# A change to a kernel

A Trainium2 kernel in raw Bass. Each change is traced through the code before it is run; then its result is given, and at the end why.

## The inputs

The reference program's inputs, by name, type and shape:

~~~text
x: float32 [6250, 64]
src: int32 [100000]
dst: int32 [100000]
edge_attr_32: float32 [100000, 32]
edge_type_2: int32 [100000]
L0_gnn_relation_emb: float32 [2, 64]
L0_gnn_att_w: float32 [128, 1]
L0_gnn_att_b: float32 [1]
L0_gnn_W_w: float32 [64, 64]
L0_gnn_W_b: float32 [64]
L1_gnn_ew1: float32 [160, 64]
L1_gnn_eb1: float32 [64]
L1_gnn_ew2: float32 [64, 64]
L1_gnn_eb2: float32 [64]
L1_gnn_nw1: float32 [128, 64]
L1_gnn_nb1: float32 [64]
L1_gnn_nw2: float32 [64, 64]
L1_gnn_nb2: float32 [64]
~~~

## The kernel

This version passes the check below. Parts that the changes do not touch are left out, as marked.

~~~python
import concourse.bass as bass
from concourse import mybir
from contextlib import ExitStack
f32 = mybir.dt.float32
i32 = mybir.dt.int32
bf16 = mybir.dt.bfloat16
f16 = mybir.dt.float16
ALU = mybir.AluOpType
ACT = mybir.ActivationFunctionType
AX = mybir.AxisListType
N = 6250
E = 100000
D = 64
A = 32
P = 128
HI = -(-N // P)
# ... lines 17 to 21 left out
NB = HI + 1
# ... lines 23 to 28 left out
R = D + A + META
# ... lines 30 to 45 left out
KE = 3
QG = 4
GR = KE * P
NSG = -(-E // (QG * GR))
NG = -(-E // GR)
GP = NSG * QG
SGE = QG * GR
LAST = E - (NSG - 1) * SGE
S = 4
SC = S * P
BG = 8
NT = GP // BG
CAP = 672
CAP_LAST = 640
# ... lines 60 to 64 left out
XW = 3 * D + 2
RW = S * XW
AR = 3 * A + 3
HW = 3 * D + 1
HS = 196
NW = 32
LAG_X = 12
RB = 8
TB = 5
QUADS = (HI - 1) // QG
TILES_F = HI * TB
# ... lines 76 to 95 left out
    for sg in range(SG_BOUND[c], SG_BOUND[c + 1]):
        SG_AT[C7 * c + LEAD + (sg - SG_BOUND[c]) * C7 // (SG_BOUND[c + 1] - SG_BOUND[c])].append(sg)
GROUPS_AT = [[j for sg in sgs for j in range(sg * QG, min(sg * QG + QG, NG))] for sgs in SG_AT]
# ... lines 99 to 103 left out
def general_path(nc, psum, sem, sems, x, src, dst, attr, etype, rel, att_w, att_b, WT, W_b,
# ... lines 105 to 111 left out
    with ctx:
        def sb(name, shape, dt=f32):
            return ctx.enter_context(nc.sbuf_tensor("g_" + name, shape, dt))
        def merged(ap):
            return ap.rearrange("p a b -> p (a b)")
# ... lines 117 to 121 left out
        attr_in = [sb(f"attr_in{s}", [P, TG, A]) for s in range(2)]
# ... lines 123 to 131 left out
        before = sb("before", [P, NB])
# ... lines 133 to 142 left out
        base = sb("base", [P, NB])
# ... lines 144 to 157 left out
        ident = sb("ident", [P, P])
        hot_all = sb("hot_all", [P, 2, TG * P])
        hot = [hot_all[:, s, :].rearrange("p (t e) -> p t e", e=P) for s in range(2)]
        both = [sb(f"both{s}", [P, TG, 2 * D]) for s in range(2)]
        zeros = sb("zeros", [P, 512], bf16)
        zero_rec = sb("zero_rec", [P, 1, R])
# ... lines 164 to 266 left out
        w_copied = sem("w_copied")
# ... lines 268 to 279 left out
        at = {}
# ... lines 281 to 291 left out
        def vector(dve):
            def chain(semaphore, start=0):
                n = [0]
                def step(ins):
                    n[0] += 1
                    ins.then_inc(semaphore, 1)
                    dve.wait_ge(semaphore, start + n[0])
# ... lines 299 to 397 left out
            def hot_matrix(s, key, k=0):
                shape = [P, TG - k, P]
# ... lines 400 to 598 left out
        def gpsimd(pool):
# ... lines 600 to 603 left out
            pool.iota(iota_b[:, :], [[1, NB]], base=0, channel_multiplier=0,
                      allow_small_or_imprecise_dtypes=True).then_inc(memset_done, 1)
            pool.memset(ones[:, :], 1.0).then_inc(memset_done, 1)
            pool.iota(iota_lo[:, :], [[1, P]], base=1, channel_multiplier=0,
                      allow_small_or_imprecise_dtypes=True).then_inc(memset_done, 1)
# ... lines 609 to 1010 left out
def bass_gnn_two_layers(nc, x, src, dst, attr, etype, rel, att_w, att_b, WT, W_b,
                        ew1, eb1, ew2, eb2, nw1, nb1, nw2, nb2, out):
    ctx = ExitStack()
    with ctx:
        pool_of = {}
        def sem(name):
            return ctx.enter_context(nc.semaphore(name))
# ... lines 1018 to 1024 left out
        def merged(ap):
            return ap.rearrange("p a b -> p (a b)")
        def upper(ap):
            return ap.bitcast(bf16).rearrange("p (n two) -> p n two", two=2)[:, :, 1]
        psum = ctx.enter_context(nc.psum_tensor("psum", [P, 8, 512], f32))
        general = general_path(nc, psum, general_sem, general_sems, x, src, dst, attr, etype, rel, att_w, att_b, WT, W_b,
                               ew1, eb1, ew2, eb2, nw1, nb1, nw2, nb2, out)
# ... lines 1032 to 1037 stand in the diff
        def sb(name, shape, dt=f32, to=ctx):
            return to.enter_context(nc.sbuf_tensor(name, shape, dt))
        ident = sb("ident", [P, P])
        ident_b = sb("ident_b", [P, P], bf16)
# ... lines 1042 to 1054 stand in the diff
        flag_f = sb("flag_f", [P, 1])
        slow_i = sb("slow_i", [P, 1], i32)
        win_row = sb("win_row", [1, NSG, QG], i32)
        dest = sb("dest", [P, GP], i32)
# ... lines 1059 to 1074 left out
        var = [sb(f"var{s}", [P, C7]) for s in range(2)]
        power = sb("power", [P, C7])
# ... lines 1077 to 1098 stand in the diff
        same_12 = sb("same_12", [P, GP], f16, by_row)
        next_to = sb("next_to", [P, NB], to=by_row)
        pick = sb("pick", [P, 2 * HI - 1], f16, by_row)
        src_r = sb("src_r", [NSG, SGE], i32, by_row)
        dst_r = sb("dst_r", [NSG, SGE], i32, by_row)
# ... lines 1104 to 1114 left out
        count_i = sb("count_i", [HI, GP], i32, by_row)
        count_j = sb("count_j", [HI, GP], i32, by_row)
        chunks_f = sb("chunks_f", [NB, GP], to=by_row)
        upto = sb("upto", [NB, GP], to=by_row)
# ... lines 1119 to 1132 stand in the diff
        xs = sb("xs", [P, HI, D])
        x1 = sb("x1", [P, HI, W])
# ... lines 1135 to 1141 left out
        sums = ExitStack()
# ... lines 1143 to 1173 left out
        stage_u = [stage[s][:, :, :].bitcast(bf16).rearrange("p q (n two) -> p q n two", two=2)[:, :, :, 1] for s in range(3)]
        rest_u = [rest_a[s][:, :, :].bitcast(bf16).rearrange("p q (n two) -> p q n two", two=2)[:, :, :, 1] for s in range(2)]
# ... lines 1176 to 1192 left out
        zero_set = sem("zero_set")
        zeroed0 = sem("zeroed0")
        zeroed1 = sem("zeroed1")
        xst_pad = sem("xst_pad")
        xst_in = sems("xst_in", 3)
        xst_split = sem("xst_split")
# ... lines 1199 to 1205 stand in the diff
        hi_T = sem("hi_T")
        cols_T = sem("cols_T")
        cols_copied = sem("cols_copied")
        h_built = sem("h_built")
        counted = sem("counted")
        win_T = sem("win_T")
        based = sem("based")
# ... lines 1213 to 1219 stand in the diff
        def fast_sems(name, n):
            return [fast_sem(f"{name}{k}") for k in range(n)]
        prior_done = fast_sem("prior_done")
        prior_copied = fast_sem("prior_copied")
        prod_ready = fast_sem("prod_ready")
        prod_halved = fast_sem("prod_halved")
# ... lines 1226 to 1240 stand in the diff
        at_copied = fast_sem("at_copied")
        at_stored = fast_sems("at_stored", 2)
        dst_b_in = fast_sems("dst_b_in", 2)
        b_ready = fast_sem("b_ready")
        x_done = fast_sem("x_done")
# ... lines 1246 to 1280 left out
        w_copied = fast_sem("w_copied")
# ... lines 1282 to 1318 left out
        at = {}
# ... lines 1320 to 1332 left out
        def attr_landed(sg):
            return attr_count[1] if sg == NSG - 1 else attr_count[0][sg]
# ... lines 1335 to 1349 stand in the diff
                    dve.wait_ge(prior_copied, t + 1)
                    if t:
                        dve.wait_ge(place_summed, t)
                    dve.tensor_tensor(prod[:, :, :, :], H[:, :, :, g], prior[t % 2][:, :, :].unsqueeze(2).to_broadcast([P, HI, KE, BG]),
                                      ALU.mult).then_inc(prod_ready, 1)
# ... lines 1355 to 1358 left out
                elif k == 2:
# ... lines 1360 to 1362 left out
                    dve.tensor_reduce(place_f[:, :, :], prod[:, 0:HI - HI // 2, :, :].rearrange("p b k g -> p k g b"), AX.X, ALU.add).then_inc(place_summed, 1)
                elif k == 3:
                    dve.wait_ge(place_summed, t + 1)
                    shape = [P, BG, KE, 2]
# ... lines 1367 to 1391 stand in the diff
                    if sg >= 3:
                        dve.wait_ge(at_done, 4 * sg - 8)
                    dve.tensor_tensor(abuf[s][:, :, :, 2 * A:3 * A], rest_a[sg % 2][:, :, :].rearrange("p q (k c) -> p q k c", k=KE),
                                      rest_u[sg % 2].rearrange("p q (k c) -> p q k c", k=KE), ALU.subtract).then_inc(attr_split, 1)
            def route_matrices(m):
                dve.wait_ge(place_ready, (2 * m + 1) // BG + 1)
                if m >= 3:
                    dve.wait_ge(at_done, 2 * m - 4)
                shape = [P, 2 * KE, SC // 2, 2]
                dve.tensor_tensor(M[m % 3][:, :, :].rearrange("p k (c two) -> p k c two", two=2),
                                  slot_no[:, :].rearrange("p (c two) -> p c two", two=2).unsqueeze(1).to_broadcast(shape),
                                  place[:, 2 * m:2 * m + 2, :, :].rearrange("p g k two -> p (g k) two").unsqueeze(2).to_broadcast(shape),
                                  ALU.is_equal).then_inc(m_ready, 1)
# ... lines 1405 to 1421 stand in the diff
                if q == 3 and i + 1 >= LAG_X and sg + 1 - LAG_X // QG < NSG:
                    node_matrices(sg + 1 - LAG_X // QG)
# ... lines 1424 to 1430 left out
            def one_hot(out, keys, nt):
                shape = [P, nt, P // 2, 2]
# ... lines 1433 to 1435 left out
            def sums_of(b):
                dve.wait_ge(weighed_ready, 2 * b + 2)
                dve.wait_ge(late_set, 2)
                dve.tensor_reduce(acc1[:, b, 0:D], weighed[b % 2][:, :, :].rearrange("p y (a d) -> p d (y a)", d=D), AX.X, ALU.add).then_inc(agg_ready, 1)
            def hot_pairs(b):
# ... lines 1441 to 1443 left out
                one_hot(hot0[b % 2][:, :, :], keyp[b % 3][:, :, :, :].rearrange("p t y two -> p (t y) two"), TB * 2 * S).then_inc(hot0_ready, 1)
# ... lines 1445 to 1471 left out
            for s in range(4):
                dve.tensor_copy(qwin[s][0:3 * A, :, :, :], ec_u.unsqueeze(1).to_broadcast([3 * A, QG, 3, D])).then_inc(qwin_set, 1)
# ... lines 1474 to 1507 left out
            def node_one_hot(sg):
                dve.wait_ge(dst1_in[sg % 2], 16 * (sg // 2 + 1))
                real = min(QG, NG - sg * QG)
# ... lines 1511 to 1559 left out
            def sums1_of(b):
                dve.wait_ge(s1_done, LAST_PIECE[b] + 1)
                dve.tensor_reduce(acc1[:, b, 0:D], psum[:, 6 + b % 2, 0:3 * D].rearrange("p (a d) -> p d a", d=D), AX.X, ALU.add).then_inc(acc_ready, 1)
# ... lines 1563 to 1590 left out
            for c in range(NC + 1):
# ... lines 1592 to 1599 left out
                    at["var1", c] = m[0]
                if c >= 1:
# ... lines 1602 to 1621 stand in the diff
                                        in_=rec[j % RB][:, :], in_offset=None).then_inc(scattered[j % RB], 16)
            for s in range(RB):
# ... lines 1624 to 1666 left out
        def fast_sync(sp, load_attr, zero_tails):
            first_rows = [sp.alloc_register(f"first_row{q}") for q in range(QG)]
            def load_windows(table, rows, done, sg):
                sp.load(first_rows, win_row[0:1, sg, :])
                for q in range(min(QG, NG - sg * QG)):
                    row = sp.snap(first_rows[q], min_val=0, max_val=N - NW)
# ... lines 1673 to 1681 stand in the diff
                sg, q = i // QG, i % QG
                if q == 0 and sg + 2 < NSG:
                    if sg >= 1:
                        sp.wait_ge(at_done, 4 * sg)
                    load_attr(sg + 2)
                if q == 1 and 1 <= sg <= NSG:
# ... lines 1688 to 1698 stand in the diff
                    sp.wait_ge(at_copied, sg * QG + real)
                    sp.dma_start(routed[sg, :, 0:real, :], U[sg % 4][0:AR, 0:real, :]).then_inc(at_stored[sg % 2], 16)
# ... lines 1701 to 1703 left out
            def load_bucket(b):
                if b >= 3:
                    sp.wait_ge(v_done, b - 2)
                sp.dma_start(rbuf[b % 3][:, :, :], rec0[b * CAP:b * CAP + TB * P, :].rearrange("(t p) w -> p t w", p=P)).then_inc(r_in[b % 3], 16)
                if b % QG == 0 and b < HI - 1:
# ... lines 1709 to 1711 left out
                    for c in range(QG):
                        lo = (b + c) * CAP + TB * P
                        sp.dma_start(rrem[k % 2][c * NW:(c + 1) * NW, 0, :], rec0[lo:lo + NW, :]).then_inc(rr_in[k % 2], 16)
# ... lines 1715 to 1718 left out
            def load_routes(sg):
                real = min(QG, NG - sg * QG)
# ... lines 1721 to 1724 left out
                sp.dma_start(U1[sg % 4][3 * A:P, 0:real, :], routed[sg, AR - 1:AR, 0:real, :].to_broadcast([NW, real, SC])).then_inc(dst1_in[sg % 2], 16)
                sp.dma_start(U1[sg % 4][0:3 * A, 0:real, :], routed[sg, 0:3 * A, 0:real, :]).then_inc(routes_in[sg % 4], 16)
# ... lines 1727 to 1753 left out
            for b in range(HI):
                if b >= 2:
                    sp.wait_ge(hT_ready, b - 1)
                sp.dma_start(merged(keyb[b % 2][:, :, :]), keyT[b * TB * S:(b + 1) * TB * S, :].rearrange("r c -> (r c)").unsqueeze(0).to_broadcast([P, TB * SC])).then_inc(keyb_in[b % 2], 16)
                if b % QG == 0 and b < HI - 1:
# ... lines 1759 to 1761 left out
                    lo = (TILES_F + k) * S
                    sp.dma_start(merged(keybr[:, :, :]), keyT[lo:lo + S, :].rearrange("r c -> (r c)").unsqueeze(0).to_broadcast([P, SC])).then_inc(keybr_in, 16)
                if b >= 3:
                    sp.wait_ge(z_added, LAST_PIECE[b - 3] + 1)
                sp.dma_start(r1buf[b % 3][:, :, :], rec1[b * CAP:b * CAP + TB * P, :].rearrange("(t p) w -> p t w", p=P)).then_inc(r1_in[b % 3], 16)
                if b % QG == 0 and b < HI - 1:
                    if k >= 2:
                        sp.wait_ge(z_added, REM_PIECE[k - 2] + 1)
                    for c in range(QG):
                        lo = (b + c) * CAP + TB * P
                        sp.dma_start(r1rem[k % 2][c * NW:(c + 1) * NW, 0, :], rec1[lo:lo + NW, :]).then_inc(r1r_in[k % 2], 16)
# ... lines 1773 to 1781 left out
        def fast_scalar(act):
            act.wait_ge(cols_copied, 3)
            act.wait_ge(consts, C_ALL)
            act.wait_ge(p_step, at["prelude"])
            def copy_prior(t):
                act.wait_ge(prior_done, t + 1)
# ... lines 1788 to 1812 stand in the diff
                    act.wait_ge(at_done, i + 1)
                    if sg >= 4:
                        act.wait_ge(x_done, 4 * sg - 12)
# ... lines 1816 to 1818 left out
                    act.activation(U[sg % 4][:, q, :], psum[:, i % 2, :], ACT.Copy).then_inc(at_copied, 1)
                if i >= LAG_X:
                    j = i - LAG_X
                    act.wait_ge(x_done, j + 1)
                    if j >= RB:
                        act.wait_ge(scattered[j % RB], 16 * (j // RB))
                    act.activation(rec[j % RB][:, :].rearrange("p (b n) -> p b n", b=2), psum[:, 2 + 2 * (j % 2):4 + 2 * (j % 2), 0:2 * XW], ACT.Copy).then_inc(rec_ready, 1)
            def pair_keys(pairs, nt, t):
                act.activation(pairs.rearrange("p t (j y) two -> p (t j) y two", y=2),
                               slot_keys(t).unsqueeze(3).to_broadcast([P, nt * S, 2, 2]), ACT.Copy).then_inc(keyp_ready, 1)
# ... lines 1829 to 1844 left out
            def copy_sums(k):
# ... lines 1846 to 1848 left out
                act.activation(nT[k % 2][:, :], pair(4)[0:W], ACT.Copy).then_inc(n_T1c, 1)
# ... lines 1850 to 1854 left out
            def copy_x1(k):
                act.wait_ge(n_T2, k + 1)
                act.activation(x1T[:, k * CW:(k + 1) * CW], pair(4)[0:W], ACT.Copy).then_inc(n_T2c, 1)
            def round_first(k):
# ... lines 1859 to 1861 left out
                for y, table in enumerate((ptab[:, chunks[k], 0, :], q_out[k % 2][:, :, 0, :])):
                    act.activation(table, pair(6).rearrange("p (h w) -> p h w", w=2 * D)[:, :, y * D:(y + 1) * D], ACT.Copy).then_inc(n_hi, 1)
            def round_second(k):
                for y, table in enumerate((ptab[:, chunks[k], 1, :], q_out[k % 2][:, :, 1, :])):
                    act.wait_ge(n_rest, 2 * k + y + 1)
                    act.activation(table, pq_rest[k % 2][:, :, y * D:(y + 1) * D], ACT.Copy).then_inc(n_mid, 1)
            def node_work(s):
# ... lines 1869 to 1877 left out
                if KEYS_STEP < s <= KEYS_STEP + NC:
                    c = s - KEYS_STEP - 1
                    if c == 0:
                        act.wait_ge(w_step, 2)
                        act.activation(M65[:, :], psum[0:W, 1, 0:D], ACT.Copy).then_inc(w_copied, 1)
                    act.wait_ge(x_lin, c + 1)
                    act.activation(x1T[0:D, c * CW:(c + 1) * CW].rearrange("p (b n) -> p b n", b=2),
                                   psum[0:D, 4 + 2 * (c % 2):6 + 2 * (c % 2), 0:CW // 2], ACT.Copy).then_inc(x_linc, 1)
# ... lines 1886 to 1891 left out
            for s in range(STEPS):
                if 0 <= s - 1 < HI:
                    weigh(s - 1)
                for i, j in enumerate(GROUPS_AT[s]):
# ... lines 1896 to 1900 left out
                    act.activation(row1[j % RB][:, :], psum[:, 2 + j % 2, 0:S * D], ACT.Copy).then_inc(row1_ready, 1)
# ... lines 1902 to 1905 left out
            for i in range(len(PIECES) + 5):
# ... lines 1907 to 1915 left out
                for b in range(HI):
                    if LAST_PIECE[b] == i - 5:
                        act.wait_ge(acc_ready, b + 1)
                        act.activation(acc1[:, b, D:W], psum[:, 6 + b % 2, 3 * D:HW], ACT.Copy).then_inc(cnt_ready, 1)
            act.wait_ge(s1_done, len(PIECES))
            for s in range(2):
                act.activation(hidT[s][D:W, :], x1T[D:W, 0:CW], ACT.Copy).then_inc(ones_set, 1)
            for c in range(NC + 1):
                if c < NC:
# ... lines 1925 to 1927 left out
                    act.activation(nT[c % 2][:, :], pair(0)[0:W], ACT.Copy).then_inc(f_Tc, 1)
# ... lines 1929 to 1932 left out
        def fast_tensor(pe):
            pe.wait_ge(consts, C_ALL)
# ... lines 1935 to 1956 stand in the diff
                for k in range(KE):
                    ins = pe.matmul(psum[:, i % 2, :], abuf[s][:, i % QG, k, :], M[i // 2 % 3][:, i % 2 * KE + k, :],
                                    start=(k == 0), stop=(k == KE - 1))
                ins.then_inc(at_done, 1)
            def rows(j):
                sg, q = j // QG, j % QG
                pe.wait_ge(b_ready, sg + 1)
# ... lines 1964 to 1981 stand in the diff
                if i >= LAG_X:
                    rows(i - LAG_X)
# ... lines 1984 to 1994 left out
            def sum_remainder(b, r):
                k, lo = b // QG, b % QG * NW
# ... lines 1997 to 2070 left out
            for s in range(STEPS):
                groups, parts = GROUPS_AT[s], 2 * (TB + 1)
# ... lines 2073 to 2087 left out
            def values(k):
# ... lines 2089 to 2091 left out
                if t0 < TB:
                    pe.wait_ge(hT_ready, b + 1)
                    for t in range(n):
                        for c in range(S):
                            lo = (t * S + c) * D
# ... lines 2097 to 2099 left out
                else:
                    q = b // QG
                    pe.wait_ge(hTr_ready, q + 1)
                    for r in range(QG):
                        for c in range(S):
                            lo = c * P + r * NW
# ... lines 2106 to 2109 left out
            def sums1_of(k):
# ... lines 2111 to 2123 left out
                if k == LAST_PIECE[b] and b < HI - 1:
                    q, lo = b // QG, b % QG * NW
# ... lines 2126 to 2167 left out
        def _(dve):
            n = [0]
            def step(ins):
                n[0] += 1
                ins.then_inc(p_step, 1)
            def settle():
                dve.wait_ge(p_step, n[0])
            for k in range(KE):
                dve.memset(src_r[64:NSG, :].rearrange("s (n k) -> s n k", k=KE)[:, :, k], (HI + k) * P).then_inc(pads, 1)
            dve.memset(dst_r[64:NSG, :], N - 1).then_inc(pads, 1)
            dve.memset(typ_r[64:NSG, :], 0).then_inc(pads, 1)
# ... lines 2179 to 2191 left out
            for b in range(HI):
                dve.tensor_scalar(merged(H[:, b, :, :]), merged(e_hi[:, :, :]), float(b), None, ALU.is_equal).then_inc(h_built, 1)
# ... lines 2194 to 2198 left out
            dve.wait_ge(consts, C_SMALL)
# ... lines 2200 to 2213 left out
            settle()
            step(dve.tensor_scalar(d_ahead[:, :], d_ahead[:, :], 0.0, None, ALU.is_gt, ALU.add, accum_out=flags[0:NSG, 4:5]))
            step(dve.tensor_scalar(d_lim[:, 1, :], d_lim[:, 3, :], float(NW - 1), None, ALU.is_gt, ALU.add, accum_out=flags[0:NSG, 0:1]))
# ... lines 2217 to 2237 stand in the diff
            settle()
            step(dve.tensor_scalar(count_j[:, :], count_i[:, :], 2, None, ALU.logical_shift_right))
            settle()
            step(dve.tensor_copy(chunks_f[0:HI, :], count_j[:, :]))
            at["chunks"] = n[0]
            settle()
            step(dve.tensor_tensor_scan(upto[:, :], chunks_f[:, :], ones[0:NB, :], 0.0, ALU.add, ALU.mult))
            settle()
            step(dve.tensor_tensor(offs[:, :], upto[:, :], chunks_f[:, :], ALU.subtract))
            at["offs"] = n[0]
# ... lines 2248 to 2256 stand in the diff
            step(dve.tensor_reduce(flag_f[:, :], psum[:, 7, P:P + 5], AX.X, ALU.add))
            at["prelude"] = n[0]
            settle()
# ... lines 2260 to 2268 left out
        def _(sp):
# ... lines 2270 to 2275 left out
            sp.wait_ge(pads, KE + 2)
# ... lines 2277 to 2281 left out
            def load_attr(sg):
                t, done = stage[sg % 3][:, :, :], attr_in[sg % 3]
                if sg < NSG - 1:
                    sp.dma_start(t, attr_v[sg * SGE * A:(sg + 1) * SGE * A].rearrange("(q p n) -> p q n", q=QG, p=P)).then_inc(done, 16)
                else:
                    e, p = sg * SGE, LAST // KE
                    sp.dma_start(t[0:p, 0, :], attr_v[e * A:(e + p * KE) * A].rearrange("(p n) -> p n", p=p)).then_inc(done, 16)
                    sp.dma_start(t[p:p + 1, 0, 0:(LAST - p * KE) * A], attr_v[(e + p * KE) * A:E * A].unsqueeze(0)).then_inc(done, 16)
            for sg in range(2):
                load_attr(sg)
            def zero_tails(rows, zero, width, done):
                whole = (HI - 1) * CAP
                sp.dma_start(rows[0:whole, :].rearrange("(b r) w -> r b w", r=CAP)[LEAST:CAP],
                             zero[:, 0:width].unsqueeze(1).to_broadcast([P, HI - 1, width])).then_inc(done, 16)
# ... lines 2296 to 2303 stand in the diff
                sp.dma_start(t[:, 0:full, 0, :], x[lo:lo + full * P, :].rearrange("(h p) d -> p h d", p=P)).then_inc(done, 16)
                if full < C7:
                    sp.dma_start(t[0:N - lo - full * P, full, 0, :], x[lo + full * P:N, :]).then_inc(done, 16)
            for c in range(3):
                load_nodes(c)
            for c in range(NC):
                sp.wait_ge(xst_packed, c + 1)
# ... lines 2311 to 2316 stand in the diff
            sp.dma_start(rel_b[:, :, :], rel.unsqueeze(0).to_broadcast([P, 2, D])).then_inc(weights_in, 16)
            for w, b, t in ((WT, W_b, W65[:, :]), (ew1[0:D, :], eb1, Eab[:, 0:D]), (ew2, eb2, ew2_65[:, :]),
# ... lines 2319 to 2323 left out
            for k in range(3):
                sp.dma_start(ec[k * A:(k + 1) * A, 0, :], ew1[2 * D:2 * D + A, :]).then_inc(weights_in, 16)
            sp.wait_ge(slow_ready, 1)
            slow = sp.value_load(slow_i[0:1, 0:1], min_val=0, max_val=10 * P)
# ... lines 2328 to 2335 stand in the diff
                    sp.wait_ge(xst_done[c], 16 * len(range(c, NC, 3)))
                enter_general(sp)
                general["sync"](sp)
        @block.gpsimd
        def _(pool):
            n = [0]
            def const(ins):
                n[0] += 1
                ins.then_inc(consts, 1)
            pool.memset(zero_rec[:, :], 0.0).then_inc(zero_set, 1)
# ... lines 2346 to 2358 left out
            const(pool.affine_select(out=next_to[:, :], in_=ones[:, 0:NB], compare_op=ALU.is_equal, fill=0.0, base=-1,
                                     pattern=[[1, NB]], channel_multiplier=-1))
            pool.wait_ge(consts, n[0])
            const(pool.affine_select(out=strict[:, 0:NB], in_=ones[:, 0:NB], compare_op=ALU.is_gt, fill=0.0, base=0,
                                     pattern=[[1, NB]], channel_multiplier=-1))
# ... lines 2364 to 2370 stand in the diff
            const(pool.memset(chunks_f[:, :], 0.0))
            assert n[0] == C_SMALL
            pool.wait_ge(typ_in, 48)
            pool.tensor_copy(typ_b[:, :], typ_r[:, :]).then_inc(p_key, 1)
            pool.wait_ge(p_step, at["key"])
            pool.wait_ge(p_key, 1)
            pool.tensor_tensor(kb_r[:, :], key_r[:, :], typ_b[:, :], ALU.mult).then_inc(p_key, 1)
# ... lines 2378 to 2380 left out
            const(pool.affine_select(out=lower_h[:, :], in_=ones[:, 0:P], compare_op=ALU.is_gt, fill=0.0, base=0,
                                     pattern=[[1, P]], channel_multiplier=-1))
            const(pool.iota(slot_no[:, :], [[1, S], [S, P]], base=1, channel_multiplier=0, allow_small_or_imprecise_dtypes=True))
            const(pool.iota(iota_key[:, :], [[1, P]], base=1, channel_multiplier=0, allow_small_or_imprecise_dtypes=True))
            const(pool.memset(power[:, :], -0.5))
# ... lines 2386 to 2393 stand in the diff
                pool.wait_ge(xst_in[c % 3], XST_LANDED[c])
                pool.tensor_tensor(t[:, :, 1, :], t[:, :, 0, :], u[:, :, 0, :], ALU.subtract).then_inc(xst_split, 1)
# ... lines 2396 to 2405 left out
        def _(act):
            act.wait_ge(dst_in, 48)
            act.activation(dst_f, dst_r[:, :], ACT.Copy).then_inc(dst_cast, 1)
            for c in range(3):
                act.wait_ge(cols_T, c + 1)
                act.activation(e_cols[:, :, :, c].rearrange("p (s q) k -> p k s q", q=QG), row_T[1 + c].rearrange("p k q s -> p k s q"), ACT.Copy).then_inc(cols_copied, 1)
            for c in range(NC):
# ... lines 2413 to 2415 left out
                act.activation(xpk[c % 3][:, :, :, :], xst_u[c % 3], ACT.Copy).then_inc(xst_packed, 1)
# ... lines 2417 to 2424 left out
        def _(pe):
# ... lines 2426 to 2431 left out
            pe.wait_ge(consts, C_IDENT_B)
            pe.wait_ge(p_step, at["hi"])
            columns(0, hi_r, hi_T)
            pe.wait_ge(consts, C_IDENT)
# ... lines 2436 to 2444 left out
            pe.wait_ge(p_step, at["dst"])
            columns(3, do_r, cols_T)
            for q in range(QG):
                ins = pe.transpose(psum[0:1, 0, q * NSG:(q + 1) * NSG], d_lim[:, 2, q:q + 1], ident[0:NSG, 0:NSG])
# ... lines 2449 to 2457 stand in the diff
            slow = pe.value_load(slow_i[0:1, 0:1], min_val=0, max_val=10 * P)
            with pe.If(slow == 0):
# ... lines 2460 to 2481 left out
~~~

## The check

Each version is built for the chip and then run in the instruction-level simulator with its race detector on. The run must end, and the outputs must be finite and agree with the reference within bounds. A version can fail by a data race, a semaphore race, a deadlock, NaN or inf, wrong values, a read of memory that it has not written, or a refusal by the build. The simulator fills memory that was never written with NaN and refuses most reads of bytes that still belong to an earlier tile. The race detector takes semaphore waits and drains, with what follows from them, as order. Queue order serves between TensorE's matmuls and transposes, except in the row-tile case below; on another engine it does not order a compute instruction's write after an earlier compute instruction's read, whatever the distance. It also counts as data races, when nothing orders them, two engines on one PSUM bank and 32-partition quadrant, reads included; two matmuls from different row tiles of one tiling mode into one bank and quadrant; and two Pool instructions in which different Q7 cores both read or both write the same 16 partitions, the cores being counted from each operand's start partition. A wait on an engine's compute instruction covers its earlier compute instructions. Most reads of SBUF or PSUM bytes last written under another tensor's name are refused, padding included.

## Change 1, to the kernel above

~~~diff
--- before.py
+++ after.py
@@ -1032,6 +1032,7 @@
         rec0 = nc.dram_tensor("rec0", (ROWS + SPARE, RW), bf16, kind="Internal").ap()
         rec1 = nc.dram_tensor("rec1", (ROWS + SPARE, S * D), f32, kind="Internal").ap()
         routed = nc.dram_tensor("routed", (NSG, AR, QG, SC), bf16, kind="Internal").ap()
+        base_d = nc.dram_tensor("base_d", (NB * GP,), f16, kind="Internal").ap()
         keyT = nc.dram_tensor("keyT", (9 * P, P), bf16, kind="Internal").ap()
         x_parts = nc.dram_tensor("x_parts", (HI * P, 3, D), bf16, kind="Internal").ap()
         q_parts = nc.dram_tensor("q_parts", (HI * P, 3, D), bf16, kind="Internal").ap()
@@ -1042,13 +1043,11 @@
         ones = sb("ones", [P, GP])
         ones_h = sb("ones_h", [P, P], f16)
         lower_h = sb("lower_h", [P, P], f16)
-        scale_p = sb("scale_p", [P, 1])
         part_i = sb("part_i", [P, 1], i32)
         part_32 = sb("part_32", [P, 1])
         iota_key = sb("iota_key", [P, P], bf16)
         part_no = sb("part_no", [P, 1])
         part_1 = sb("part_1", [P, 1])
-        chunk_4 = sb("chunk_4", [P, 1])
         bound = sb("bound", [P, 5])
         zero_rec = sb("zero_rec", [P, RW], bf16)
         flags = sb("flags", [P, 5])
@@ -1077,22 +1076,25 @@
         rstd = [sb(f"rstd{s}", [P, C7]) for s in range(2)]
         first = ExitStack()
         group_4 = sb("group_4", [P, GP], to=first)
+        base_h = sb("base_h", [NB, GP], f16, first)
+        base_2 = sb("base_2", [NB, GP, 2], f16, first)
+        delta_h = sb("delta_h", [NB, GP], f16, first)
+        row_4 = sb("row_4", [NB, P], f16, first)
         slot_no = sb("slot_no", [P, SC], f16, first)
         strict = sb("strict", [P, 2 * D], to=first)
         moved = sb("moved", [P, 2 * D], to=first)
-        diag_on = sb("diag_on", [P, NB], to=first)
         H = sb("H", [P, HI, KE, GP], f16, first)
         e_cols = sb("e_cols", [P, GP, KE, 3], bf16, first)
         same = sb("same", [P, KE, GP], f16, first)
         stage = [sb(f"stage{s}", [P, QG, KE * A], to=first) for s in range(3)]
         abuf = [sb(f"abuf{s}", [P, QG, KE, P], bf16, first) for s in range(3)]
-        xwin = [sb(f"xwin{s}", [P, QG, XW], bf16, first) for s in range(3)]
-        bd_h = sb("bd_h", [P, GP], f16, first)
         split = ExitStack()
         xst = [sb(f"xst{s}", [P, C7, 3, D], to=split) for s in range(3)]
         xpk = [sb(f"xpk{s}", [P, C7, 3, D], bf16, split) for s in range(3)]
         split.close()
         M = [sb(f"M{s}", [P, 2 * KE, SC], bf16, first) for s in range(3)]
+        xwin = [sb(f"xwin{s}", [P, 3 * D], bf16, first) for s in range(3)]
+        B = [sb(f"B{s}", [P, SC], bf16, first) for s in range(3)]
         U = [sb(f"U{s}", [P, QG, SC], bf16, first) for s in range(4)]
         by_row = ExitStack()
         e_hi = sb("e_hi", [P, KE, GP], f16, by_row)
@@ -1119,14 +1121,12 @@
         offs = sb("offs", [NB, GP], to=by_row)
         over = int_r[0:NB, 0:GP].bitcast(f32)
         by_row.close()
-        diag = sb("diag", [D + NB, NB, GP], f16, first)
+        base_row = sb("base_row", [1, NB, GP], f16, first)
+        cmp = [sb(f"cmp{s}", [NB, BG, P], f16, first) for s in range(2)]
         place = sb("place", [P, GP, KE, 2], f16, first)
         prior = [sb(f"prior{s}", [P, HI, BG], f16, first) for s in range(2)]
         prod = sb("prod", [P, HI, KE, BG], f16, first)
         place_f = sb("place_f", [P, KE, BG], to=first)
-        jump = sb("jump", [P, NB, BG], f16, first)
-        delta_c = [sb(f"delta_c{s}", [P, NB * BG], f16, first) for s in range(2)]
-        jump_f = sb("jump_f", [P, BG], to=first)
         rest_a = [sb(f"rest_a{s}", [P, QG, KE * A], to=first) for s in range(2)]
         rec = [sb(f"rec_row{s}", [P, RW], bf16, first) for s in range(RB)]
         first.close()
@@ -1199,7 +1199,6 @@
         xst_packed = sem("xst_packed")
         xst_done = sems("xst_done", 3)
         dst_cast = sem("dst_cast")
-        win_set = sem("win_set")
         weights_in = sem("weights_in")
         p_step = sem("p_step")
         p_key = sem("p_key")
@@ -1213,7 +1212,8 @@
         flagged = sem("flagged")
         slow_ready = sem("slow_ready")
         left = sem("left")
-        diag_dve = sem("diag_dve")
+        base_out = sem("base_out")
+        base_in = sem("base_in")
         unused = list(pool_of.values())
         def fast_sem(name):
             return unused.pop() if unused else sem("fast_" + name)
@@ -1226,15 +1226,12 @@
         place_summed = fast_sem("place_summed")
         place_ready = fast_sem("place_ready")
         jump_done = fast_sem("jump_done")
-        delta_copied = fast_sem("delta_copied")
-        jump_ready = fast_sem("jump_ready")
-        jump_summed = fast_sem("jump_summed")
+        cmp_ready = fast_sem("cmp_ready")
         dest_ready = fast_sem("dest_ready")
         attr_in = sems("attr_in", 3)
         attr_rest = fast_sem("attr_rest")
         attr_split = fast_sem("attr_split")
         keys_in = fast_sem("keys_in")
-        rest_in = fast_sem("rest_in")
         xwin_in = fast_sems("xwin_in", 3)
         m_ready = fast_sem("m_ready")
         at_done = fast_sem("at_done")
@@ -1335,15 +1332,11 @@
         def enter_general(eng):
             eng.drain().then_inc(left, 1)
             eng.wait_ge(left, 5)
-        C_IDENT_B, C_IDENT, C_SMALL, C_ALL = 2, 5, 17, 29
+        C_IDENT_B, C_IDENT, C_SMALL, C_ALL = 2, 5, 17, 26
         def fast_vector(dve):
             dve.wait_ge(cols_T, 3)
             dve.wait_ge(p_step, at["prelude"])
-            for b in range(NB):
-                dve.tensor_scalar(diag[:, b, :], bd_h[0:D + NB, :], diag_on[0:D + NB, b:b + 1], None, ALU.mult).then_inc(diag_dve, 1)
             dve.wait_ge(consts, C_ALL)
-            for s in range(3):
-                dve.tensor_copy(xwin[s][3 * A:P, :, 3 * D:XW], ident[3 * A:P, 3 * A:3 * A + 2].unsqueeze(1).to_broadcast([NW, QG, 2])).then_inc(win_set, 1)
             def chore(t, k):
                 g = slice(t * BG, (t + 1) * BG)
                 if k == 0:
@@ -1367,25 +1360,21 @@
                     dve.tensor_tensor(place[:, g, :, :], place_f[:, :, :].rearrange("p k g -> p g k").unsqueeze(3).to_broadcast(shape),
                                       same[:, :, g].rearrange("p k g -> p g k").unsqueeze(3).to_broadcast(shape), ALU.add).then_inc(place_ready, 1)
                 elif k == 4:
-                    dve.wait_ge(delta_copied, t + 1)
-                    if t:
-                        dve.wait_ge(jump_summed, t)
-                    dve.scalar_tensor_tensor(merged(jump[:, :, :]), psum[:, 7, 0:NB * BG], chunk_4[:, 0:1], delta_c[t % 2][:, :],
-                                             ALU.is_le, ALU.mult).then_inc(jump_ready, 1)
+                    if t >= 2:
+                        dve.wait_ge(jump_done, t - 1)
+                    shape = [NB, BG, P // 2, 2]
+                    dve.tensor_tensor(cmp[t % 2][:, :, :].rearrange("b g (r two) -> b g r two", two=2),
+                                      row_4[:, :].rearrange("b (r two) -> b r two", two=2).unsqueeze(1).to_broadcast(shape),
+                                      base_2[:, g, :].unsqueeze(2).to_broadcast(shape), ALU.is_ge).then_inc(cmp_ready, 1)
                 elif k == 5:
-                    dve.wait_ge(jump_ready, t + 1)
-                    if t:
-                        dve.wait_ge(dest_ready, t)
-                    dve.tensor_reduce(jump_f[:, :], jump[:, :, :].rearrange("p b g -> p g b"), AX.X, ALU.add).then_inc(jump_summed, 1)
-                elif k == 6:
-                    dve.wait_ge(jump_summed, t + 1)
-                    dve.tensor_scalar(dest[:, g], jump_f[:, :], part_no[:, 0:1], None, ALU.add).then_inc(dest_ready, 1)
+                    dve.wait_ge(jump_done, t + 1)
+                    dve.tensor_scalar(dest[:, g], psum[:, 7, 0:BG], part_no[:, 0:1], None, ALU.add).then_inc(dest_ready, 1)
             def split_attr(sg, k):
                 s = sg % 3
                 if k == 0:
                     dve.wait_ge(attr_in[s], attr_landed(sg))
                     if sg >= 2:
-                        dve.wait_ge(rest_in, sg - 1)
+                        dve.wait_ge(keys_in, sg - 1)
                     dve.tensor_tensor(rest_a[sg % 2][:, :, :], stage[s][:, :, :], stage_u[s], ALU.subtract).then_inc(attr_rest, 1)
                 else:
                     dve.wait_ge(attr_rest, sg + 1)
@@ -1405,17 +1394,17 @@
             def node_matrices(sg):
                 dve.wait_ge(dst_b_in[sg % 2], 16 * (sg // 2 + 1))
                 real = min(QG, NG - sg * QG)
-                dve.tensor_scalar(U[sg % 4][2 * NW:3 * NW, 0:real, :], U[sg % 4][2 * NW:3 * NW, 0:real, :], part_32[2 * NW:3 * NW, 0:1], None, ALU.is_equal).then_inc(b_ready, 1)
+                dve.tensor_scalar(B[sg % 3][0:real * NW, :], B[sg % 3][0:real * NW, :], part_32[0:real * NW, 0:1], None, ALU.is_equal).then_inc(b_ready, 1)
             for k in range(2):
                 split_attr(0, k)
-            for k in range(7):
+            for k in range(6):
                 chore(0, k)
             for s in range(3):
                 dve.wait_ge(xst_done[s], 16 * len(range(s, NC, 3)))
             route_matrices(0)
             for i in range(NG + LAG_X):
                 t, r, sg, q = i // BG + 1, i % BG, i // QG, i % QG
-                if t < NT and r >= 1:
+                if t < NT and 1 <= r <= 6:
                     chore(t, r - 1)
                 if q < 2 and sg + 1 < NSG:
                     split_attr(sg + 1, q)
@@ -1602,20 +1591,8 @@
                     dve.wait_ge(f_rstd, c)
                     scale(xs[:, chunks[c - 1], :], (c - 1) % 2).then_inc(f_ready, 1)
         def fast_gpsimd(pool):
-            def copy_keys(sg):
-                pool.wait_ge(attr_in[sg % 3], attr_landed(sg))
-                if sg >= 3:
-                    pool.wait_ge(at_done, 4 * sg - 8)
-                pool.tensor_copy(abuf[sg % 3][:, :, :, 0:A], stage_u[sg % 3].rearrange("p q (k c) -> p q k c", k=KE))
-                pool.tensor_copy(abuf[sg % 3][:, :, :, 3 * A:AR], e_cols[:, sg * QG:(sg + 1) * QG, :, :]).then_inc(keys_in, 1)
-            pool.wait_ge(cols_copied, 3)
             pool.wait_ge(zeroed0, 32)
-            for sg in range(LAG_X // QG + 1):
-                copy_keys(sg)
             for j in range(NG):
-                sg = (j + LAG_X) // QG + 1
-                if j % QG == 0 and sg < NSG:
-                    copy_keys(sg)
                 pool.wait_ge(rec_ready, j + 1)
                 pool.wait_ge(dest_ready, j // BG + 1)
                 pool.indirect_dma_start(out=rec0, out_offset=bass.IndirectOffsetOnAxis(ap=dest[:, j:j + 1], axis=0),
@@ -1673,9 +1650,13 @@
                     rows(q, table[bass.ds(row, NW), :, :]).then_inc(done, 16)
             def load_x_windows(sg):
                 def window(q, parts):
-                    return sp.dma_start(xwin[sg % 3][2 * NW:3 * NW, q, 0:3 * D], parts.rearrange("r a d -> r (a d)"))
+                    return sp.dma_start(xwin[sg % 3][q * NW:(q + 1) * NW, :], parts.rearrange("r a d -> r (a d)"))
                 load_windows(x_parts, window, xwin_in[sg % 3], sg)
-            sp.wait_ge(win_set, 3)
+            sp.wait_ge(cols_T, 3)
+            sp.wait_ge(base_out, 16)
+            sp.dma_start(base_row[:, :, :].rearrange("o b g -> o (b g)"), base_d.unsqueeze(0)).then_inc(base_in, 16)
+            sp.wait_ge(zero_set, 1)
+            zero_tails(rec0, zero_rec[:, :], RW, zeroed0)
             for s in range(3):
                 sp.wait_ge(xst_done[s], 16 * len(range(s, NC, 3)))
             for i in range(NG + LAG_X):
@@ -1688,11 +1669,12 @@
                     k = sg - 1
                     real = min(QG, NG - k * QG)
                     sp.wait_ge(at_stored[k % 2], 16 * (k // 2 + 1))
+                    if k >= 3:
+                        sp.wait_ge(x_done, 4 * k - 8)
                     if k >= 2:
                         sp.wait_ge(b_ready, k - 1)
-                    sp.dma_start(U[k % 4][2 * NW:3 * NW, 0:real, :], routed[k, AR - 1:AR, 0:real, :].to_broadcast([NW, real, SC])).then_inc(dst_b_in[k % 2], 16)
-                    if k >= 3:
-                        sp.wait_ge(x_done, 4 * k - 8)
+                    sp.dma_start(B[k % 3][0:real * NW, :],
+                                 routed[k, AR - 1, 0:real, :].unsqueeze(1).to_broadcast([real, NW, SC])).then_inc(dst_b_in[k % 2], 16)
                     load_x_windows(k)
                 if q == QG - 1 and sg < NSG:
                     real = min(QG, NG - sg * QG)
@@ -1788,25 +1770,24 @@
                 if t >= 2:
                     act.wait_ge(prod_ready, t - 1)
                 act.activation(merged(prior[t % 2][:, :, :]), psum[:, 6, 0:HI * BG], ACT.Copy).then_inc(prior_copied, 1)
-            def copy_deltas(t):
-                act.wait_ge(jump_done, t + 1)
-                if t >= 2:
-                    act.wait_ge(jump_ready, t - 1)
-                act.activation(delta_c[t % 2][:, :], psum[:, 6, 0:NB * BG], ACT.Copy).then_inc(delta_copied, 1)
+            def copy_keys(sg):
+                act.wait_ge(attr_in[sg % 3], attr_landed(sg))
+                if sg >= 3:
+                    act.wait_ge(at_done, 4 * sg - 8)
+                act.activation(abuf[sg % 3][:, :, :, 0:A], stage_u[sg % 3].rearrange("p q (k c) -> p q k c", k=KE), ACT.Copy)
+                act.activation(abuf[sg % 3][:, :, :, 3 * A:AR], e_cols[:, sg * QG:(sg + 1) * QG, :, :], ACT.Copy)
             def copy_rest(sg):
                 act.wait_ge(attr_rest, sg + 1)
-                if sg >= 3:
-                    act.wait_ge(at_done, 4 * sg - 8)
-                act.activation(abuf[sg % 3][:, :, :, A:2 * A], rest_u[sg % 2].rearrange("p q (k c) -> p q k c", k=KE), ACT.Copy).then_inc(rest_in, 1)
+                act.activation(abuf[sg % 3][:, :, :, A:2 * A], rest_u[sg % 2].rearrange("p q (k c) -> p q k c", k=KE), ACT.Copy).then_inc(keys_in, 1)
+            copy_keys(0)
             copy_rest(0)
             copy_prior(0)
-            copy_deltas(0)
             for i in range(NG + LAG_X):
                 t, r, sg, q = i // BG + 1, i % BG, i // QG, i % QG
                 if t < NT and r == 0:
                     copy_prior(t)
-                if t < NT and r == 2:
-                    copy_deltas(t)
+                if q == 1 and sg + 1 < NSG:
+                    copy_keys(sg + 1)
                 if q == 2 and sg + 1 < NSG:
                     copy_rest(sg + 1)
                 if i < NG:
@@ -1935,22 +1916,21 @@
             def prior_sums(t):
                 g = slice(t * BG, (t + 1) * BG)
                 if t:
-                    pe.wait_ge(delta_copied, t)
+                    pe.wait_ge(prior_copied, t)
                 for k in range(KE):
                     pe.matmul(psum[:, 6, 0:HI * BG], lower_h[:, :], H[:, :, k, g], start=(k == 0), stop=False)
-                pe.matmul(psum[:, 6, 0:HI * BG], ones_h[0:NB, :], diag[0:NB, 0:HI, g], start=False, stop=True).then_inc(prior_done, 1)
+                pe.matmul(psum[:, 6, 0:HI * BG], ones_h[0:1, :], base_row[0:1, 0:HI, g], start=False, stop=True).then_inc(prior_done, 1)
             def jumps(t):
-                g = slice(t * BG, (t + 1) * BG)
+                pe.wait_ge(cmp_ready, t + 1)
                 if t:
-                    pe.wait_ge(jump_ready, t)
-                pe.matmul(psum[:, 7, 0:NB * BG], ones_h[0:NB, :], diag[0:NB, :, g], start=True, stop=True)
-                pe.wait_ge(prior_copied, t + 1)
-                pe.matmul(psum[:, 6, 0:NB * BG], ones_h[D:D + NB, :], diag[D:D + NB, :, g], start=True, stop=True).then_inc(jump_done, 1)
+                    pe.wait_ge(dest_ready, t)
+                for g in range(BG):
+                    ins = pe.matmul(psum[:, 7, g:g + 1], cmp[t % 2][:, g, :], delta_h[:, t * BG + g:t * BG + g + 1], start=True, stop=True)
+                ins.then_inc(jump_done, 1)
             def route(i):
                 s = i // QG % 3
                 pe.wait_ge(attr_split, i // QG + 1)
                 pe.wait_ge(keys_in, i // QG + 1)
-                pe.wait_ge(rest_in, i // QG + 1)
                 pe.wait_ge(m_ready, i // 2 + 1)
                 if i >= 2:
                     pe.wait_ge(at_copied, i - 1)
@@ -1964,18 +1944,21 @@
                 pe.wait_ge(xwin_in[sg % 3], 16 * QG * (sg // 3) + 16 * min(QG, NG - sg * QG))
                 if j >= 2:
                     pe.wait_ge(rec_ready, j - 1)
+                lo = q * NW
                 for c in range(S):
-                    ins = pe.matmul(psum[:, 2 + 2 * (j % 2) + c // 2, c % 2 * XW:(c % 2 + 1) * XW], U[sg % 4][2 * NW:P, q, c * P:(c + 1) * P], xwin[sg % 3][2 * NW:P, q, :],
+                    row = psum[:, 2 + 2 * (j % 2) + c // 2, c % 2 * XW:(c % 2 + 1) * XW]
+                    pe.matmul(row[:, 0:3 * D], B[sg % 3][lo:lo + NW, c * P:(c + 1) * P], xwin[sg % 3][lo:lo + NW, :], start=True, stop=True)
+                    ins = pe.matmul(row[:, 3 * D:XW], U[sg % 4][3 * A:3 * A + 2, q, c * P:(c + 1) * P], ident_b[3 * A:3 * A + 2, 3 * A:3 * A + 2],
                                     start=True, stop=True)
                 ins.then_inc(x_done, 1)
-            pe.wait_ge(diag_dve, NB)
+            pe.wait_ge(base_in, 16)
             prior_sums(0)
             jumps(0)
             for i in range(NG + LAG_X):
                 t, r = i // BG + 1, i % BG
                 if t < NT and r == 0:
                     prior_sums(t)
-                if t < NT and r == 2:
+                if t < NT and r == 6:
                     jumps(t)
                 if i < NG:
                     route(i)
@@ -2217,21 +2200,16 @@
             step(dve.tensor_tensor(same[:, 2, :], same[:, 2, :], same_12[:, :], ALU.add))
             step(dve.tensor_scalar(strict[:, D:D + NB], next_to[:, :], -1.0, None, ALU.mult))
             step(dve.tensor_tensor(moved[:, D:D + NB], ident[:, 0:NB], next_to[:, :], ALU.subtract))
-            step(dve.tensor_tensor(diag_on[:, :], ident[:, 0:NB], ident[:, D:D + NB], ALU.add))
             step(dve.tensor_scalar(part_i[:, :], part_i[:, :], NW - 1, None, ALU.bitwise_and))
-            step(dve.tensor_scalar(bound[:, 4:5], part_no[:, :], float(D), None, ALU.is_lt))
             step(dve.tensor_scalar(bound[:, 1:2], ident[:, HI - 1:HI], float(CAP_LAST - CAP), float(CAP), ALU.mult, ALU.add))
             step(dve.tensor_scalar(bound[:, 2:3], ident[:, HI - 1:HI], float(LEAST_LAST - LEAST), float(LEAST), ALU.mult, ALU.add))
             step(dve.tensor_scalar(bound[:, 3:4], ident[:, HI:NB], float(P - 1000000), 1000000.0, ALU.mult, ALU.add))
-            step(dve.tensor_scalar(bound[:, 0:1], part_no[:, :], float(D + 1), float(CAP), ALU.is_ge, ALU.mult))
+            step(dve.tensor_scalar(bound[:, 0:1], part_no[:, :], 1.0, float(CAP), ALU.is_ge, ALU.mult))
             settle()
             step(dve.tensor_scalar(part_32[:, :], part_i[:, :], 1, None, ALU.add))
-            step(dve.tensor_scalar(scale_p[:, :], bound[:, 4:5], float(S - 1), 1.0, ALU.mult, ALU.add))
-            step(dve.tensor_tensor(bound[:, 0:1], bound[:, 0:1], bound[:, 4:5], ALU.add))
+            step(dve.scalar_tensor_tensor(bound[:, 0:1], ident[:, HI:NB], float(CAP_LAST - CAP), bound[:, 0:1], ALU.mult, ALU.add))
             settle()
-            step(dve.scalar_tensor_tensor(bound[:, 0:1], ident[:, D + HI:D + NB], float(CAP_LAST - CAP), bound[:, 0:1], ALU.mult, ALU.add))
-            settle()
-            step(dve.tensor_scalar(group_4[:, :], group_4[:, :], ident[:, D + HI:D + NB], bound[:, 0:1], ALU.mult, ALU.add))
+            step(dve.tensor_scalar(group_4[:, :], group_4[:, :], ident[:, HI:NB], bound[:, 0:1], ALU.mult, ALU.add))
             at["strict"] = n[0]
             dve.wait_ge(counted, 1)
             step(dve.tensor_scalar(count_i[:, :], psum[0:HI, 4, 0:GP], float(S - 1), None, ALU.add))
@@ -2248,9 +2226,13 @@
             step(dve.tensor_scalar(flags[0:HI, 1:2], upto[0:HI, GP - 1:GP], bound[0:HI, 1:2], None, ALU.is_gt))
             step(dve.tensor_scalar(flags[0:HI, 2:3], upto[0:HI, GP - 1:GP], bound[0:HI, 2:3], None, ALU.is_lt))
             dve.wait_ge(based, 1)
+            step(dve.tensor_scalar(base_h[:, :], psum[0:NB, 5, 0:GP], float(S), 1.0, ALU.mult, ALU.add))
+            at["base"] = n[0]
+            dve.wait_ge(based, 2)
             step(dve.tensor_scalar(over, psum[0:NB, 5, 0:GP], bound[0:NB, 3:4], None, ALU.is_gt, ALU.add, accum_out=flags[0:NB, 3:4]))
             at["flags"] = n[0]
-            step(dve.scalar_tensor_tensor(bd_h[0:D + NB, :], psum[0:D + NB, 5, 0:GP], scale_p[0:D + NB, 0:1], group_4[0:D + NB, :], ALU.mult, ALU.add))
+            step(dve.tensor_tensor(delta_h[:, :], psum[0:NB, 6, 0:GP], group_4[0:NB, :], ALU.add))
+            step(dve.tensor_scalar(base_2[:, :, :], psum[0:NB, 5, 0:GP].unsqueeze(2).to_broadcast([NB, GP, 2]), float(S), 1.0, ALU.mult, ALU.add))
             dve.wait_ge(win_T, 1)
             step(dve.tensor_copy(win_row[:, :, :].rearrange("o s q -> o q s"), psum[0:1, 0, 0:GP].rearrange("o (q s) -> o q s", q=QG)))
             dve.wait_ge(flagged, 1)
@@ -2296,8 +2278,6 @@
                 p = (CAP_LAST - LEAST_LAST) // 2
                 sp.dma_start(rows[whole + LEAST_LAST:ROWS, :].rearrange("(r p) w -> p r w", p=p),
                              zero[0:p, 0:width].unsqueeze(1).to_broadcast([p, 2, width])).then_inc(done, 16)
-            sp.wait_ge(zero_set, 1)
-            zero_tails(rec0, zero_rec[:, :], RW, zeroed0)
             def load_nodes(c):
                 t, done, lo = xst[c % 3], xst_in[c % 3], c * C7 * P
                 full = min(C7, (N - lo) // P)
@@ -2311,6 +2291,8 @@
                 sp.dma_start(x_parts[c * C7 * P:(c + 1) * C7 * P].rearrange("(h p) a d -> p h a d", p=P), xpk[c % 3][:, :, :, :]).then_inc(xst_done[c % 3], 16)
                 if c + 3 < NC:
                     load_nodes(c + 3)
+            sp.wait_ge(p_step, at["base"])
+            sp.dma_start(base_d.rearrange("(b g) -> b g", b=NB), base_h[:, :]).then_inc(base_out, 16)
             sp.wait_ge(consts, C_SMALL + 6)
             sp.dma_start(attw_b[:, :, :], att_w.rearrange("(h d) o -> o h d", h=2).to_broadcast([P, 2, D])).then_inc(weights_in, 16)
             sp.dma_start(attb_b[:, :], att_b.unsqueeze(0).to_broadcast([P, 1])).then_inc(weights_in, 16)
@@ -2328,8 +2310,8 @@
             with sp.If(slow == 0):
                 fast_sync(sp, load_attr, zero_tails)
             with sp.Else():
-                sp.wait_ge(zeroed0, 32)
                 sp.wait_ge(weights_in, 16 * WEIGHTS)
+                sp.wait_ge(base_out, 16)
                 for sg in range(2):
                     sp.wait_ge(attr_in[sg], 16)
                 for c in range(3):
@@ -2364,7 +2346,7 @@
             const(pool.iota(part_no[:, :], [[0, 1]], base=0, channel_multiplier=1, allow_small_or_imprecise_dtypes=True))
             const(pool.iota(part_i[:, :], [[0, 1]], base=0, channel_multiplier=1))
             const(pool.iota(part_1[:, :], [[0, 1]], base=1, channel_multiplier=1, allow_small_or_imprecise_dtypes=True))
-            const(pool.iota(chunk_4[:, :], [[0, 1]], base=1, channel_multiplier=S, allow_small_or_imprecise_dtypes=True))
+            const(pool.iota(row_4[:, :], [[S, P]], base=1, channel_multiplier=0, allow_small_or_imprecise_dtypes=True))
             const(pool.iota(group_4[:, :], [[0, GP // RB], [P, RB]], base=0, channel_multiplier=0, allow_small_or_imprecise_dtypes=True))
             const(pool.memset(flags[:, :], 0.0))
             const(pool.iota(d_ahead[:, :], [[int(PER_GROUP), QG]], base=AHEAD_NODES - 8, channel_multiplier=int(PER_GROUP) * QG, allow_small_or_imprecise_dtypes=True))
@@ -2386,8 +2368,6 @@
             const(pool.memset(Eab[:, :], 0.0))
             for s in range(3):
                 const(pool.memset(abuf[s][:, :, :, :], 0.0))
-            for s in range(3):
-                const(pool.memset(xwin[s][:, :, :], 0.0))
             assert n[0] == C_ALL
             for c in range(NC):
                 t, u = xst[c % 3], xst_u[c % 3]
@@ -2449,9 +2429,10 @@
             ins.then_inc(win_T, 1)
             pe.wait_ge(p_step, at["strict"])
             pe.wait_ge(p_step, at["chunks"])
-            pe.matmul(psum[0:D + NB, 5, 0:GP], strict[0:NB, 0:D + NB], chunks_f[:, :], start=True, stop=False)
+            pe.matmul(psum[0:NB, 5, 0:GP], strict[0:NB, 0:NB], chunks_f[:, :], start=True, stop=True).then_inc(based, 1)
+            pe.matmul(psum[0:NB, 6, 0:GP], strict[0:NB, D:D + NB], chunks_f[:, :], start=True, stop=False)
             pe.wait_ge(p_step, at["offs"])
-            pe.matmul(psum[0:D + NB, 5, 0:GP], moved[0:NB, 0:D + NB], offs[:, :], start=False, stop=True).then_inc(based, 1)
+            pe.matmul(psum[0:NB, 6, 0:GP], moved[0:NB, D:D + NB], offs[:, :], start=False, stop=True).then_inc(based, 1)
             pe.wait_ge(p_step, at["flags"])
             pe.matmul(psum[:, 7, P:P + 5], ones[:, 0:P], flags[:, :], start=True, stop=True).then_inc(flagged, 1)
             pe.wait_ge(slow_ready, 1)
~~~

### Trace

1. Hunks in order.
   - DRAM scratch `base_d` is added. `scale_p`, `chunk_4`, `diag_on`, `bd_h`, `diag`, `jump`, `delta_c` and `jump_f` go.
   - `base_h`, `base_2`, `delta_h`, `row_4`, `base_row`, `cmp` and `B` come. `xwin` becomes [P, 3*D] and moves behind `split`.
   - Semaphores `base_out`, `base_in`, `cmp_ready` replace `win_set`, `diag_dve`, `delta_copied`, `jump_ready`, `jump_summed` and `rest_in`.
   - `C_ALL` goes from 29 to 26.
   - DVE chores 4 to 6 become 4 and 5, and `node_matrices` works on `B`.
   - Pool loses `copy_keys`, which goes to ScalarE.
   - Sync loads `base_row`, zeroes the rec0 tails late, and fills `B` and `xwin` by quadrant.
   - PE `prior_sums`, `jumps` and `rows` change (banks 6, 7, and 2 to 5).
   - The prelude uses banks 5 and 6 with two `based` increments.

2. Sizes. HI = 49, NB = 50, NSG = 66, GP = 264, NG = 261, NT = 33, SC = 512, XW = 194. Per partition, about 34.2 KB leaves and 37.1 KB comes, partly overlaid. The total cannot be formed from the printed lines.

3. Constants count. Three `xwin` memsets are gone, so 29 - 3 = 26 = `C_ALL`. `row_4` takes `chunk_4`'s place, so `C_SMALL` stays 17 and still covers it for the DVE.

4. Prelude. The PE writes bank 5 and increments `based` to 1, then runs the bank 6 group with start=True, then start=False, which raises it to 2. The DVE reads bank 5 after 1, and banks 5 and 6 after 2. While the DVE reads bank 5, the PE writes bank 6. These are separate banks, so no collision arises. The row 0 flag is now `part_no >= 1`, and the `HI` column carries the last-bucket correction, so the two old halves (offset 0 and offset D) collapse to offset 0 consistently.

5. `base_d` round trip. The store waits `p_step` at `at["base"]`. The load waits `base_out` 16, the full count. `prior_sums(0)` waits `base_in` 16. `base_row` overlays `by_row` tensors. The load is issued inside `fast_sync`, after `slow_ready`, which the prelude's last flag sum feeds, and after `cols_T` 3. The `offs` and `chunks_f` matmuls lie behind `based`. The printed readers are finished.

6. `prior_sums`: could bank 6 be overwritten before its copy? `pe.wait_ge(prior_copied, t)` precedes t's matmuls, and `copy_prior(t - 1)` makes the t-th increment. The prelude's bank 6 read precedes `at["prelude"]`, and the path through the slow flag orders it before `prior_sums(0)`. The K = 1 matmul on `ones_h[0:1]` starts at partition 0 beside K = 128 ones, so it is a different tiling mode from theirs and not the one-mode case.

7. `jumps`, t = 0: `cmp_ready` 1, eight matmuls of one column, `jump_done` 1. Then the DVE reads `psum[:, 7, 0:BG]` and makes `dest_ready` 1. At t = 1 the PE waits `cmp_ready` 2 and `dest_ready` 1. At t = 2 the DVE's `cmp[0]` rewrite waits `jump_done` 1. All eight start=True groups are complete in one matmul, so clearing the bank's bits loses nothing. Timing: for t = 1 the DVE builds `cmp` at i = 5 (r - 1 = 4), the PE runs at i = 6 before `route(6)`, and chore 5 waits at i = 6. No cycle is seen. The last, t = 32, sits at i = 248 to 255, below 273.

8. `copy_keys` on ScalarE. `act.wait_ge(cols_copied, 3)` covers `e_cols`. For sg = 3 it waits `at_done` 4, the four routes of sg = 0, before rewriting `abuf[0]`. `copy_rest(3)` comes later on the same queue, behind that same wait. `keys_in` is raised on `copy_rest`, whose completion covers the two earlier ScalarE writes. `split_attr` waits `keys_in` sg - 1 before reusing `rest_a`. At sg = 2 that is 1, and it holds.

9. `B` and `xwin` reuse. For k = 3 the sync queue waits `x_done` 4, so all groups of k = 0 have been multiplied. `b_ready` k - 1 keeps the shared parity semaphore `dst_b_in` clean. The region under `xst`/`xpk` waits for all `xst_done` stores. The last supergroup has real = 1, giving `B[2][0:32]` and `xwin[2][0:32]` for k = 65, which `rows(260)` with q = 0 reads exactly. The `B` load has a [128, 512] destination and a [4, 32, 512] source, with equal element counts; the Trainium skill does not say whether the builder takes that.

10. `rows(j)`, the operands. For j = 0, sg = 0, q = 0, lo = 0, bank 2 + c // 2. With c = 0:
    - `pe.matmul(row[:, 0:3 * D], B[0][0:32, 0:128], xwin[0][0:32, :])` has K = 32 from partition 0, so row tile 0. It writes bank 2, columns 0 to 191, all 128 partitions.
    - `pe.matmul(row[:, 3 * D:XW], U[0][96:98, 0, 0:128], ident_b[96:98, 96:98])` has K = 2 from partition 96, so row tile 96. It writes bank 2, columns 192 to 193, all 128 partitions.

    Both contractions fit a 32-row tile and both outputs span 128 columns of the array, so the tiling mode is the same. The old code had one K = 64 matmul from partition 64 per c, always one row tile.

11. Does anything order the two? No wait stands between them. The only increment is `ins.then_inc(x_done, 1)` after c = 3. The waits on `b_ready`, `xwin_in` and `rec_ready` come before the loop. Queue order would serve within one row tile, but the Trainium skill's PSUM page states that two TensorE writes from different row tiles of one mode into one bank and quadrant raise `PSUM_COLLISION`, even with disjoint columns. The check names the same case as a data race.

12. Middle and last trips. c = 1 returns to row tile 0 in bank 2 directly behind the row tile 96 write, colliding again. For q = 1 and q = 2 the pairs are (32, 96) and (64, 96). For q = 3 both are at 96 and that group is clean. j = 260 has q = 0 and collides. Roughly three quarters of all groups carry it, the first at i = `LAG_X` = 12. Across groups, j and j + 2 share banks behind `rec_ready` j - 1, so only the pairs inside a group matter.

13. Remaining. `U` rows 96 and 97 reach the PE through `at_copied`, the routed store, `dst_b_in` and `b_ready`. The Pool scatter still waits `zeroed0` 32 although the zeroing moved into the fast branch, and the slow branch dropped the matching wait and waits `base_out`. No earlier failure shows.

14. Weighing. The `B` load's differing ranks are the only build doubt. The row-tile pair in `rows` is present on every schedule, from j = 0, with no wait between its members. The forecast is a data race reported on PSUM bank 2 at the first `rows` call.

Verdict before the run: it fails with a data race (chance of passing: 6 in 100).

### Result

The version failed with a data race.

~~~text
PsumBankConflict: PSUM bank conflict (core 0): PE WRITE(psum) and the earlier PE WRITE(psum) both use PSUM bank 2, partitions 0-31, and nothing orders them: the earlier instruction is PE instruction #271 and engine PE is only synchronized with PE instructions through #264. PSUM collision: two Tensor Engine matmuls from different row tiles (stationary operands at SBUF partitions 0 and 96, tiling mode 32x128) write the same PSUM bank quadrant (partitions 0-127 and 0-127) without ordering. The PE array runs different row tiles of one tiling mode concurrently; on trn2 this is NRT error 1004 (PSUM_COLLISION) at 4 or more fp32 columns per matmul and silently wrong sums at 1-2 columns.
Prior Instruction I-19197 :  PE Matmult wait:S[w_copied]>=64 out=[dt.float32@psum_set+1024:[[4096, 128], [1, 192]]] in=[dt.bfloat16@xwin0_set:[[192, 32], [1, 192]], dt.bfloat16@B0_set:[[512, 32], [1, 128]]] start_tensor_calc=True stop_tensor_calc=True tile_size=(32, 128) tile_position=(0, 0) 
Current Instruction I-19198 :  PE Matmult out=[dt.float32@psum_set+1216:[[4096, 128], [1, 2]]] in=[dt.bfloat16@ident_b_set+12384:[[128, 2], [1, 2]], dt.bfloat16@U0_set+196608:[[2048, 2], [1, 128]]] start_tensor_calc=True stop_tensor_calc=True tile_size=(32, 128) tile_position=(96, 0) 
~~~

## Trying a fix

Steps 10 and 11 found this: I-19197 and I-19198 are the two matmuls of `rows(0)` at c = 0, tile positions (0, 0) and (96, 0), both in bank 2. A repair must order each change of row tile; one completed semaphore wait per group suffices once the four window products go first.

~~~diff
--- before.py
+++ after.py
@@ -1241,4 +1241,5 @@
         b_ready = fast_sem("b_ready")
         x_done = fast_sem("x_done")
+        x_rows = fast_sem("x_rows")
         rec_ready = fast_sem("rec_ready")
         scattered = fast_sems("scattered", RB)
@@ -1948,5 +1949,9 @@
                 for c in range(S):
                     row = psum[:, 2 + 2 * (j % 2) + c // 2, c % 2 * XW:(c % 2 + 1) * XW]
-                    pe.matmul(row[:, 0:3 * D], B[sg % 3][lo:lo + NW, c * P:(c + 1) * P], xwin[sg % 3][lo:lo + NW, :], start=True, stop=True)
+                    ins = pe.matmul(row[:, 0:3 * D], B[sg % 3][lo:lo + NW, c * P:(c + 1) * P], xwin[sg % 3][lo:lo + NW, :], start=True, stop=True)
+                ins.then_inc(x_rows, 1)
+                pe.wait_ge(x_rows, j + 1)
+                for c in range(S):
+                    row = psum[:, 2 + 2 * (j % 2) + c // 2, c % 2 * XW:(c % 2 + 1) * XW]
                     ins = pe.matmul(row[:, 3 * D:XW], U[sg % 4][3 * A:3 * A + 2, q, c * P:(c + 1) * P], ident_b[3 * A:3 * A + 2, 3 * A:3 * A + 2],
                                     start=True, stop=True)
~~~

The fourth window matmul raises `x_rows` to j + 1, and its completion covers the three before it, so no write from row tile 96 meets an open one. Group j + 2 returns to these banks only behind `rec_ready`. The columns are disjoint and each matmul is a whole group, so cleared bits lose nothing. One semaphore is added where the change freed several. The remaining risk is a later fault in the scatter or in the reuse of space, neither yet reached. Chance of passing: 84 in 100.

The patched version passed the check.

The run confirms the cure: with the window products split from the key products by one wait, the check passes, including the scatter and the reuse of space; it was not run on a chip. "A repair must order each change of row tile" is too wide: the step from row tile 96 to the next group's row tile stays unordered, in other banks. The wait is needless where q = 3, since both operands then start at partition 96.

## Why change 1 failed

The deciding rule stands in the check and in the Trainium skill's PSUM page: two TensorE writes from different row tiles of one tiling mode into one bank and quadrant need ordering. The rule goes by bank and quadrant, so the disjoint columns in the message do not help. Before the change, each `c` had one K = 64 matmul, always from partition 64, so queue order served. A chip is exposed to the fault: for such writes the page measured error 1004 at 4 or more columns per matmul and silently wrong sums at 1 to 2, though not this pair of 192 and 2 columns.

The trace in hindsight. The forecast was right, and steps 10 and 11 decided it. Step 11 words the page too strongly in one place: its disjoint-column measurements are for pairs of two different engines, and its rule for two row tiles names only the bank and quadrant. The wait of 64 in the message fits 16 * QG for the first supergroup's windows, so the first `rows` call is likely, as forecast.

One slip, in step 12: "j and j + 2 share banks behind `rec_ready` j - 1". For that pair the later group waits for j + 1; the code's `j - 1` counts from the later index. The conclusion stands, and the patched version bears it out: it orders only the pairs inside a group.

Steps 5 and 6 lean on left-out lines for what raises `slow_ready`. The run settles the build doubt of steps 9 and 14: the `B` load was accepted.

To carry over. When one matmul is split into several small-K matmuls writing the same PSUM bank and quadrant, work out each one's row tile from its operands' start partition; different row tiles of one tiling mode need a completed wait or a drain between them, even on disjoint columns.
